# Rebalancing of the first layer norm, the transposed-input reassembly and the residual step over the Pool, Scalar, Vector and SP queues

A Trainium2 kernel in raw Bass, reviewed for correctness before it was run.

## The reference

~~~python
import numpy as np
import jax
import jax.numpy as jnp
def _softmax(x, axis=-1):
    return jax.nn.softmax(x, axis=axis)
def _gelu(x):
    return jax.nn.gelu(x, approximate=True)
def _silu(x):
    return jax.nn.silu(x)
def _sigmoid(x):
    return jax.nn.sigmoid(x)
def _layernorm(x, axis=-1, eps=1e-05):
    m = jnp.mean(x, axis=axis, keepdims=True)
    v = jnp.var(x, axis=axis, keepdims=True)
    return (x - m) / jnp.sqrt(v + eps)
def _scatter_add(tgt, idx, src, axis=0):
    return tgt.at[idx].add(src)
def _segment_sum(src, seg, n):
    return jax.ops.segment_sum(src, seg, n)
kernel_name = 'mk_seq_preln_d1_jaxref_r2_7b48f2'
def setup_inputs(seed: int=0):
    np.random.seed(seed)
    _w = jnp.asarray
    def _L0_attn_setup():
        import jax, jax.numpy as jnp
        import numpy as np
        D_MODEL = 512
        D_STATE = 128
        key = jax.random.key(seed)
        ks = jax.random.split(key, 16)
        dm, ds = (D_MODEL, D_STATE)
        def lin(kw, kb, out_f, in_f):
            bound = 1.0 / np.sqrt(in_f)
            W = jax.random.uniform(kw, (out_f, in_f), jnp.float32, -bound, bound)
            b = jax.random.uniform(kb, (out_f,), jnp.float32, -bound, bound)
            return (W, b)
        x = jax.random.normal(ks[0], (8, 1024, dm), jnp.float32)
        A = jax.random.normal(ks[1], (ds, ds), jnp.float32) * 0.05
        B_w, B_b = lin(ks[2], ks[3], ds, dm)
        C_w, C_b = lin(ks[4], ks[5], dm, ds)
        D_w, D_b = lin(ks[6], ks[7], dm, dm)
        s_w1, s_b1 = lin(ks[8], ks[9], dm // 2, dm)
        s_w2, s_b2 = lin(ks[10], ks[11], ds, dm // 2)
        g_w, g_b = lin(ks[12], ks[13], dm, dm)
        return {'x': x, 'A': A, 'B_w': B_w, 'B_b': B_b, 'C_w': C_w, 'C_b': C_b, 'D_w': D_w, 'D_b': D_b, 's_w1': s_w1, 's_b1': s_b1, 's_w2': s_w2, 's_b2': s_b2, 'g_w': g_w, 'g_b': g_b}
    _L0_attn_in = _L0_attn_setup()
    def _L0_ffn_setup():
        import jax, jax.numpy as jnp
        import numpy as np
        B, S, H, E = (2, 4096, 512, 8)
        SCALE = 0.5
        key = jax.random.key(seed)
        k1, k2 = jax.random.split(key)
        x = jax.random.normal(k1, (B, S, H), dtype=jnp.float32)
        gate_w = jax.random.normal(k2, (E, H), dtype=jnp.float32) * 0.02
        coeff = SCALE * (1.0 + 0.05 * jnp.arange(E, dtype=jnp.float32))
        expert_w = coeff[:, None, None] * jnp.eye(H, dtype=jnp.float32)
        return {'x': x, 'gate_w': gate_w, 'expert_w': expert_w}
    _L0_ffn_in = _L0_ffn_setup()
    _d = {'L0_attn_x': _L0_attn_in['x'], 'L0_attn_A': _L0_attn_in['A'], 'L0_attn_B_w': _L0_attn_in['B_w'], 'L0_attn_B_b': _L0_attn_in['B_b'], 'L0_attn_C_w': _L0_attn_in['C_w'], 'L0_attn_C_b': _L0_attn_in['C_b'], 'L0_attn_D_w': _L0_attn_in['D_w'], 'L0_attn_D_b': _L0_attn_in['D_b'], 'L0_attn_s_w1': _L0_attn_in['s_w1'], 'L0_attn_s_b1': _L0_attn_in['s_b1'], 'L0_attn_s_w2': _L0_attn_in['s_w2'], 'L0_attn_s_b2': _L0_attn_in['s_b2'], 'L0_attn_g_w': _L0_attn_in['g_w'], 'L0_attn_g_b': _L0_attn_in['g_b'], 'L0_ffn_gate_w': _L0_ffn_in['gate_w'], 'L0_ffn_expert_w': _L0_ffn_in['expert_w']}
    _x0 = _d['L0_attn_x']
    _d['L0_attn_x'] = jax.random.normal(jax.random.fold_in(jax.random.key(seed), 1), (2, 4096, 512), dtype=_x0.dtype)
    del _x0
    return _d
def reference(L0_attn_x, L0_attn_A, L0_attn_B_w, L0_attn_B_b, L0_attn_C_w, L0_attn_C_b, L0_attn_D_w, L0_attn_D_b, L0_attn_s_w1, L0_attn_s_b1, L0_attn_s_w2, L0_attn_s_b2, L0_attn_g_w, L0_attn_g_b, L0_ffn_gate_w, L0_ffn_expert_w):
    def _L0_attn_ref(x, A, B_w, B_b, C_w, C_b, D_w, D_b, s_w1, s_b1, s_w2, s_b2, g_w, g_b):
        import jax, jax.numpy as jnp
        import numpy as np
        D_MODEL = 512
        D_STATE = 128
        s = jax.nn.sigmoid(jax.nn.silu(jnp.einsum('btd,hd->bth', x, s_w1) + s_b1) @ s_w2.T + s_b2)
        Bt = jnp.einsum('btd,sd->bts', x, B_w) + B_b
        u = Bt * s
        h0 = jnp.zeros((x.shape[0], A.shape[0]), x.dtype)
        def step(h, u_t):
            h = h @ A.T + u_t
            return (h, h)
        _, hs = jax.lax.scan(step, h0, jnp.swapaxes(u, 0, 1))
        hs = jnp.swapaxes(hs, 0, 1)
        y = jnp.einsum('bts,ds->btd', hs, C_w) + C_b + jnp.einsum('btd,ed->bte', x, D_w) + D_b
        gate = jax.nn.sigmoid(jnp.einsum('btd,ed->bte', x, g_w) + g_b)
        return y * gate
    def _L0_ffn_ref(x, gate_w, expert_w):
        import jax, jax.numpy as jnp
        import numpy as np
        B, S, H, E = (2, 4096, 512, 8)
        SCALE = 0.5
        scores = jnp.einsum('bsh,eh->bse', x, gate_w)
        chosen = jnp.argmax(scores, axis=-1)
        onehot = jax.nn.one_hot(chosen, gate_w.shape[0], dtype=x.dtype)
        expert_out = jnp.einsum('bsh,efh->bsef', x, expert_w)
        return x + jnp.einsum('bsef,bse->bsf', expert_out, onehot)
    x = L0_attn_x
    x = x + _L0_attn_ref(_layernorm(x, axis=-1), L0_attn_A, L0_attn_B_w, L0_attn_B_b, L0_attn_C_w, L0_attn_C_b, L0_attn_D_w, L0_attn_D_b, L0_attn_s_w1, L0_attn_s_b1, L0_attn_s_w2, L0_attn_s_b2, L0_attn_g_w, L0_attn_g_b)
    x = x + _L0_ffn_ref(_layernorm(x, axis=-1), L0_ffn_gate_w, L0_ffn_expert_w)
    return x
_drawn_inputs = setup_inputs
def setup_inputs(seed=0):
    import zlib
    import numpy as np
    out = dict(_drawn_inputs(seed))
    spreads = {}
    factors = {'L0_attn_B_b': 8.0,
     'L0_attn_D_b': 4.368,
     'L0_attn_s_w1': 6.165,
     'L0_attn_s_b1': 46.174,
     'L0_attn_s_w2': 6.0,
     'L0_attn_s_b2': 64.0,
     'L0_attn_g_b': 8.0}
    for name, (base, spread) in spreads.items():
        noise = np.random.default_rng([zlib.crc32(name.encode()), seed]).standard_normal(out[name].shape)
        drawn = base * np.exp(spread * noise) if base else spread * noise
        out[name] = jnp.asarray(drawn.astype(out[name].dtype))
    for name, factor in factors.items():
        out[name] = (out[name] * factor).astype(out[name].dtype)
    return out
~~~

## The kernel before

This version passed the check below.

Parts that the change does not touch are left out, as marked.

~~~python
import concourse.bass as bass
from concourse import mybir
from contextlib import ExitStack
def preln_ssm_moe_kernel(nc, x, A, B_w, B_b, C_w, C_b, D_w, D_b, s_w1, s_b1, s_w2, s_b2, g_w, g_b,
                         gate_w, expert_w, out):
    f32, f32r, bf16 = mybir.dt.float32, mybir.dt.float32r, mybir.dt.bfloat16
    i32, u16 = mybir.dt.int32, mybir.dt.uint16
    ALU, ACT, AX = mybir.AluOpType, mybir.ActivationFunctionType, mybir.AxisListType
    P = 128
    NB, S, D = x.shape
    NS = A.shape[0]
    DH = s_w1.shape[0]
    E = expert_w.shape[0]
    KD, KH = D // P, DH // P
    EPS = 1e-5
    TB = 512
    SB = TB // NB
    NT = TB // P
    NBLK = NB * S // TB
    LASTB = NBLK - 1
    J = 2
    PAIRS = SB // J
    CW = PAIRS * NB
    CH = PAIRS // 2
    CHUNK = 2 * J
    LEVELS = [2 ** i for i in range((CH - 1).bit_length())]
    NSTEP = 3 + len(LEVELS) + 1
    POWERS = [1, J] + [CHUNK * o for o in LEVELS]
    RW = D + 4
    SHIFT, RSTD, TID = D, D + 1, D + 2
    REG = NB * S + P
    DUMMY = E * REG
    SLOTS = NB * S // P + E - 1
    OOB = NB * S
    RING = 3
    M, R = 2 * NT, NT
    FULL = SLOTS // M
    LOOSE = 3
    EARLY = ((NBLK - 2) * TB // P - (E - 1)) // M
    FIRST = EARLY * M
    TABLE = max(FIRST, SLOTS - FIRST)
    AT_ONCE = 3
    MIXED = LOOSE * M
    QUAD = P // NT
    SC_RANK, SC_COUNT, SC_TURN = P, P + NT * E, 2 * P
    x_t = [x[n].rearrange("(b t p) d -> b p t d", t=SB // P, p=P) for n in range(NB)]
    out_rows = out.rearrange("n s d -> (n s) d")
    turned_w = nc.dram_tensor("turned_experts", (E, P, 2 * KD * D), f32, kind="Internal").ap()
    routed = nc.dram_tensor("routed_rows", (DUMMY + P, RW), f32, kind="Internal").ap()
# ... lines 50 to 52 left out
    with ExitStack() as keep:
        def psum(name):
            return keep.enter_context(nc.psum_tensor(name, [P, 512], f32))
        def sem(name):
            return keep.enter_context(nc.semaphore(name))
        def kb(name, shape, dt=f32):
            return keep.enter_context(nc.sbuf_tensor(name, shape, dt))
        Y = [psum(f"y{i}") for i in range(NT)]
        G, TP, SA, SC = psum("gates"), psum("turned"), psum("scan"), psum("scores")
        XT_BANKS = [SA, TP, G, SC]
# ... lines 63 to 104 left out
        with ExitStack() as main:
            def sb(name, shape, dt=f32):
                return main.enter_context(nc.sbuf_tensor(name, shape, dt))
# ... lines 108 to 126 left out
        with ExitStack() as later:
            def at(name, shape, dt=f32r):
                return later.enter_context(nc.sbuf_tensor(name, shape, dt))
            late = at("last_x1T_late_hi", [P, KD, 2 * P]), at("last_x1T_late_lo", [P, KD, 2 * P])
            at("unused_columns", [P, NT, RW - D], f32)
            x2L = [(at("last_x1T_hi", [P, KD, 2 * P]), at("last_x1T_lo", [P, KD, 2 * P])), late]
            We = at("experts", [P, E, 2, KD, D])
        first_of, last_of = (z[:, :, j, :] for j in range(J))
        middle, end = (last_of.rearrange("p (c a) n -> p a c n", a=2)[:, a] for a in range(2))
        powT, powP = yb[:].rearrange("p t d -> p (t d)"), gate[:].rearrange("p t d -> p (t d)")
        raw_C, raw_A, raw_gate = powT[:, 10 * NS:14 * NS], powT[:, 14 * NS:15 * NS], powP[0:E, 8 * NS:8 * NS + D]
        S_ = {}
        for name in ("first_half_loaded bias_loaded cols_loaded A_loaded s1_loaded aux_loaded xin_loaded consts_made consts2_made pad_made ident_made "
                     "bias_sum w_turned w_hi w_lo pow_psum pow_copied pow_hi pow_lo "
                     "gate_stats gate_mean gate_centred stats1 mv1_ready ve1_ready rstd1_ready neg1_ready shift1_ready xn_ready xn_late xT_psum x_halves joined xT_hi xT_lo "
                     "s1_psum s1_sig silu_ready silu_hi silu_lo bt_psum s2_psum sel_ready "
                     "scan_psum scan_part scan_sum scan_hi scan_lo down_psum h_sum h_last h_hi h_lo u_ready carry_ready "
                     "g_psum g_sum gate_ready y_psum yb_ready gated x1_ready "
                     "stats2 mv2_ready ve2_ready rstd2_ready negm2_ready shift_ready x2T_psum x2T_hi x2T_lo "
                     "scoresT_psum scoresT_ready scores_psum scores_ready top_ready sig_warm hit_ready cand_ready best_ready onehot_ready "
                     "rank_psum pos_ready picked_ready run_ready dest_ready ids_ready ends_ready pad_sent "
                     "x1_halves x1_joined experts_in table_step slot_iota_made expert_table need_table row_table "
                     "slot_norm slot_turned slot_hi slot_lo slot_psum slot_ids odd_norm odd_halves odd_joined slot_result").split():
            S_[name] = sem(name)
        w_loaded, w_flip, w_sent = ([sem(f"expert_{what}{j}") for j in range(2)] for what in ("loaded", "flip", "sent"))
        w_halved, w_joined, w_high, w_low, w_ident = ([sem(f"expert_{what}{j}") for j in range(2)]
                                                      for what in ("halved", "joined", "high", "low", "with_identity"))
        odd_flip = [sem("odd_flip0"), sem("odd_flip1")]
        raw_loaded = [sem(f"raw_loaded{r}") for r in range(RING)]
        x_turned = [sem("x_turned_even"), sem("x_turned_odd")]
        x1_turned = [sem("x1_turned_third"), sem("x1_turned_fourth")]
        xres_loaded = [sem("xres_loaded_even"), sem("xres_loaded_odd")]
# ... lines 159 to 171 left out
        def in_pairs(t, cols=CW):
            return t[:, 0:cols].rearrange("p (c n) -> p c n", n=NB)
        def planes(tile):
            return tile.bitcast(u16).rearrange("p (d h) -> p h d", h=2)
        def turn_of(b, i):
            return NT * (b - 1) + i
        def turned_rows(b, i):
            return x2L[2 * i // NT] if b == LASTB else x2T if i < NT // 2 else x2T_late
        JOBS = []
# ... lines 181 to 194 left out
        RAW_NEED = [32, 16, 16]
        PREP_BANKS, POW_BANK = Y[:NT - 1], Y[NT - 1]
        JOB_LOAD = ([(S_["s1_loaded"], 16)] * KD + [(raw_loaded[0], RAW_NEED[0])] * 2
# ... lines 198 to 202 left out
        PK = [1] + [2 ** i for i in range(1, POWERS[-1].bit_length() - 1)]
# ... lines 204 to 209 left out
        ROUNDS = [[("T", 1, 0, 0)], [("T", 2, 1, 1), ("P", 2, 1, 1)],
# ... lines 211 to 213 left out
        COPIED = [sum(len(done) for done in ROUNDS[:n]) for n in range(len(ROUNDS) + 1)]
        STAGES = [[("pow", 0), ("pow", 1), ("pow", 2), ("job", 0), ("pow", 3), ("job", 1), ("job", 2), ("pow", 4)]
# ... lines 216 to 226 left out
        def turn_bank(b, i):
            return ((SA, G) if b == LASTB else (TP, Y[NT - 1]))[i % 2]
        def by_dma(b, i):
            return 0 < b < LASTB - 1 and i >= NT // 2
        def x1_on_pe(b, i):
# ... lines 232 to 253 left out
        def _(sp):
            def load_x(b, n):
                if b == 1:
                    sp.wait_ge(S_["xT_psum"], NT)
                elif b > 1:
                    sp.wait_ge(S_["x_halves"], turn_of(b - 1, 2 * n + 1) + 1)
                sp.dma_start(xin[:, 2 * n:2 * n + 2, :], x_t[n][b]).then_inc(S_["xin_loaded"], 16)
            def flip(b, i):
                n = turn_of(b, i)
                sp.wait_ge(S_["x_halves"], n + 1)
                wait(sp, S_["joined"], n - 1)
                sp.dma_start_transpose(flipped[n % 2][:], halves[n % 2][:]).then_inc(x_turned[n % 2], 16)
            def load_residual(b, q, turn):
                wait(sp, rows_sent[q], 16 * NT * turn)
                for n in range(NB):
                    sp.dma_start(xrow[q][:, 2 * n:2 * n + 2, 0:D], x_t[n][b]).then_inc(xres_loaded[q], 16)
            for n, loaded in enumerate((S_["first_half_loaded"], S_["xin_loaded"])):
                sp.dma_start(xin[:, 2 * n:2 * n + 2, :], x_t[n][0]).then_inc(loaded, 16)
            sp.dma_start(raw[:, 0, 0:KH], s_w1.rearrange("(f p) d -> p f d", p=P)).then_inc(S_["s1_loaded"], 16)
            sp.dma_start(raw[:, 0, 2], B_w).then_inc(raw_loaded[0], 16)
# ... lines 274 to 311 left out
            for b in range(NBLK):
                last = b == LASTB
                if last:
                    sp.wait_ge(S_["joined"], NT * LASTB)
                    take_expert(0)
                if b > 0:
# ... lines 318 to 324 left out
                if last:
                    sp.wait_ge(S_["bt_psum"], NBLK)
                    sp.wait_ge(S_["silu_lo"], KH * NBLK)
                    take_expert(1)
                    sp.wait_ge(S_["s2_psum"], NBLK)
                    sp.wait_ge(S_["scan_lo"], NSTEP * LASTB + 1)
                    sp.wait_ge(S_["xT_lo"], NT * NBLK)
                    take_expert(2)
                    for j in range(2):
                        store_piece(LASTB, j)
                if by_dma(b - 1, NT - 1):
                    for j in range(2):
                        sp.wait_ge(S_["x1_halves"], 2 * (b - 2) + j + 1)
                        sp.dma_start_transpose(x1_flipped[j], x1_halves[j]).then_inc(x1_turned[j], 16)
                for n in range(NB):
                    if not last:
                        flip(b + 1, 2 * n)
                        flip(b + 1, 2 * n + 1)
                    if b + 2 < NBLK:
                        load_x(b + 2, n)
                    if n == 0 and b > 1:
                        load_residual(b, b % 2, b // 2)
                if 0 < b < LASTB:
                    store_piece(b, 0)
                elif b == 0:
                    for j in range(2):
                        flip_piece(0, j)
                        load_piece(1, j)
            def load_slot(s, m):
# ... lines 354 to 416 left out
        def _(pool):
# ... lines 418 to 422 left out
            for ins in made:
                ins.then_inc(S_["consts_made"], 1)
            pool.wait_ge(S_["consts_made"], len(made))
            nc.gpsimd.affine_select(out=ident[:], in_=ident[:], compare_op=ALU.not_equal, fill=1.0, base=0,
                                    pattern=[[-1, P]], channel_multiplier=1).then_inc(S_["ident_made"], 1)
            nc.gpsimd.affine_select(out=tri[:], in_=tri[:], compare_op=ALU.is_gt, fill=0.0, base=0,
                                    pattern=[[1, P]], channel_multiplier=-1).then_inc(S_["consts2_made"], 1)
            for tile, pattern, mult in ((run[:], [[REG, E]], 0), (e_iota[:], [[0, NT], [1, E]], 0),
                                        (slot_iota[:], [[1, TABLE]], 0)):
                nc.gpsimd.iota(tile, pattern=pattern, base=0, channel_multiplier=mult,
                               allow_small_or_imprecise_dtypes=True).then_inc(S_["consts2_made"], 1)
            nc.gpsimd.memset(padrow[:].bitcast(i32)[:, TID:TID + 1], OOB).then_inc(S_["pad_made"], 1)
            for q in range(2):
                nc.gpsimd.iota(xrow[q][:].bitcast(i32)[:, :, TID].rearrange("p (n t) -> p n t", n=NB),
                               pattern=[[S, NB], [P, SB // P]], base=(q - 2) * SB,
                               channel_multiplier=1).then_inc(S_["ids_ready"], 1)
            def rstd1(b):
                counted_waits(pool, (S_["mv1_ready"], b + 1))
                nc.gpsimd.tensor_scalar(ve1[:], mv1[:, :, 1], EPS, None, ALU.add).then_inc(S_["ve1_ready"], 1)
                pool.wait_ge(S_["ve1_ready"], b + 1)
                if b > 0:
                    pool.wait_ge(S_["xn_ready"], NT + NT // 2 * (b - 1))
                    wait(pool, S_["xn_late"], NT // 2 * (b - 1))
                nc.gpsimd.tensor_tensor(rs1[:], ve1[:], mhalf[:], ALU.pow).then_inc(S_["rstd1_ready"], 1)
                counted_waits(pool, (S_["shift1_ready"], b))
                nc.gpsimd.tensor_scalar(neg1[:], mv1[:, :, 0], -1.0, None, ALU.mult).then_inc(S_["neg1_ready"], 1)
                counted_waits(pool, (S_["neg1_ready"], b + 1), (S_["rstd1_ready"], b + 1))
                nc.gpsimd.tensor_tensor(shift1[:], neg1[:], rs1[:], ALU.mult).then_inc(S_["shift1_ready"], 1)
            def residual(b, q):
                pool.wait_ge(xres_loaded[q], 16 * NB * (b // 2 + 1))
                for i in range(NT):
                    pool.wait_ge(S_["gate_ready"], NT * b + i + 1)
                    pool.wait_ge(S_["yb_ready"], NT * b + i + 1)
                    for part in (slice(0, D // 2), slice(D // 2, D)):
                        ins = nc.gpsimd.tensor_tensor(yb[:, i, part], yb[:, i, part], gate[:, i, part], ALU.mult)
                    ins.then_inc(S_["gated"], 1)
                    pool.wait_ge(S_["gated"], NT * b + i + 1)
                    for part in (slice(0, D // 2), slice(D // 2, D)):
                        ins = nc.gpsimd.tensor_tensor(xrow[q][:, i, part], xrow[q][:, i, part], yb[:, i, part], ALU.add)
                    ins.then_inc(S_["x1_ready"], 1)
            def rstd2(b, q):
                row_i = xrow[q][:].bitcast(i32)[:, :, TID]
                counted_waits(pool, (S_["mv2_ready"], b + 1))
                nc.gpsimd.tensor_scalar(ve2[:], mv2[:, :, 1], EPS, None, ALU.add).then_inc(S_["ve2_ready"], 1)
                pool.wait_ge(S_["ve2_ready"], b + 1)
                nc.gpsimd.tensor_tensor(xrow[q][:, :, RSTD], ve2[:], mhalf[:], ALU.pow).then_inc(S_["rstd2_ready"], 1)
                counted_waits(pool, (S_["shift_ready"], b))
                nc.gpsimd.tensor_scalar(negm2[:], mv2[:, :, 0], -1.0, None, ALU.mult).then_inc(S_["negm2_ready"], 1)
                counted_waits(pool, (S_["rstd2_ready"], b + 1), (S_["negm2_ready"], b + 1))
                nc.gpsimd.tensor_tensor(xrow[q][:, :, SHIFT], negm2[:], xrow[q][:, :, RSTD], ALU.mult
                                        ).then_inc(S_["shift_ready"], 1)
                counted_waits(pool, (S_["ids_ready"], b + 2))
                nc.gpsimd.tensor_scalar(row_i, row_i, float(2 * SB), None, ALU.add).then_inc(S_["ids_ready"], 1)
            def scatter(b, q, tiles=range(NT)):
                counted_waits(pool, (S_["dest_ready"], b + 1), (S_["shift_ready"], b + 1),
                              (S_["ids_ready"], b + 3))
                for i in tiles:
                    nc.gpsimd.indirect_dma_start(
                        out=routed, out_offset=bass.IndirectOffsetOnAxis(ap=dest[q][:, i:i + 1], axis=0),
                        in_=xrow[q][:, i, :], in_offset=None).then_inc(rows_sent[q], 16)
            def add_identity(b, j):
                f = expert_piece(b, j)[1]
                pool.wait_ge(w_loaded[j], 16 * (b + 1))
                part = w_raw[j][:, f * P:(f + 1) * P]
                nc.gpsimd.tensor_tensor(part, part, ident[:], ALU.add).then_inc(w_ident[j], 1)
            def normalise_late(b, i):
                pool.wait_ge(S_["shift1_ready"], b + 1)
                nc.gpsimd.tensor_scalar(xin[:, i, :], xin[:, i, :], rs1[:, i:i + 1], shift1[:, i:i + 1],
                                        ALU.mult, ALU.add).then_inc(S_["xn_late"], 1)
            def body(b, q):
                if b > 0:
                    residual(b - 1, 1 - q)
                if b < LASTB:
                    rstd1(b + 1)
                if b >= 2:
                    scatter(b - 2, q)
                if 0 < b < LASTB:
                    for j in range(2):
                        add_identity(b + 1, j)
                if b < LASTB:
                    normalise_late(b + 1, 2)
                    normalise_late(b + 1, 3)
                if b > 0:
                    rstd2(b - 1, 1 - q)
            rstd1(0)
            for b in range(NBLK):
                body(b, b % 2)
            scatter(LASTB - 1, 0)
            def slot_rows_of(s, m, turn):
                r, rturn = kept(s, m, turn)
                counted_waits(pool, (row_loaded[m], 16 * (turn + 1)), (out_sent[r], 16 * rturn))
                nc.gpsimd.tensor_copy(ids[r][:], rows[m].bitcast(i32)[:, TID:TID + 1]).then_inc(S_["slot_ids"], 1)
            def slot_store(s, r):
                counted_waits(pool, (S_["slot_result"], s + 1), (S_["slot_ids"], s + 1))
                nc.gpsimd.indirect_dma_start(
                    out=out_rows, out_offset=bass.IndirectOffsetOnAxis(ap=ids[r][:, 0:1], axis=0),
                    in_=res[r], in_offset=None, bounds_check=OOB - 1, oob_is_err=False
# ... lines 520 to 537 left out
        def _(act):
# ... lines 539 to 578 left out
                    at = (2 * pair + i) * QUAD
                    ins = nc.scalar.activation(scT[at:at + 2 * E, :], score_bank(b)[0:2 * E, SC_TURN + i * P:SC_TURN + (i + 1) * P],
                                               ACT.Copy)
                ins.then_inc(S_["scoresT_ready"], 1)
            def gates(b, i):
                act.wait_ge(S_["g_sum"], NT * b + i + 1)
                nc.scalar.activation(gate[:, i, :], gate[:, i, :], ACT.Sigmoid).then_inc(S_["gate_ready"], 1)
            def normalise1(b, i):
                act.wait_ge(S_["shift1_ready"], b + 1)
                nc.scalar.activation(xin[:, i, :], xin[:, i, :], ACT.Identity, bias=shift1[:, i:i + 1],
                                     scale=rs1[:, i:i + 1]).then_inc(S_["xn_ready"], 1)
            def halve(b, i):
                n = turn_of(b, i)
                if i < NT // 2:
                    normalise1(b, i)
                    act.wait_ge(S_["xn_ready"], NT + NT // 2 * (b - 1) + i + 1)
                else:
                    act.wait_ge(S_["xn_late"], NT // 2 * (b - 2) + i + 1)
                wait(act, x_turned[n % 2], 16 * (n // 2))
                nc.scalar.activation(halves[n % 2][:].rearrange("p (h d) -> p h d", h=2), planes(xin[:, i, :]), ACT.Copy
                                     ).then_inc(S_["x_halves"], 1)
            def halve_piece(b, j):
                act.wait_ge(w_ident[j], b + 1)
                wait(act, w_flip[j], 16 * b)
                nc.scalar.activation(w_halves[j].rearrange("p (h d) -> p h d", h=2), planes(w_raw[j]), ACT.Copy
                                     ).then_inc(w_halved[j], 1)
            def join_piece(b, j):
                act.wait_ge(w_flip[j], 16 * (b + 1))
                wait(act, w_low[j], b)
                nc.scalar.activation(planes(w_whole[j].rearrange("p k t -> p (k t)")),
                                     w_flipped[j].rearrange("p (h k) t -> p h (k t)", h=2), ACT.Copy
                                     ).then_inc(w_joined[j], 1)
                act.wait_ge(w_joined[j], b + 1)
                wait(act, w_sent[j], 16 * b)
                nc.scalar.activation(w_parts[j][:, 0], w_whole[j], ACT.Copy).then_inc(w_high[j], 1)
            def join(b, i):
                n = turn_of(b, i)
                act.wait_ge(x_turned[n % 2], 16 * (n // 2 + 1))
                if n > 1:
                    act.wait_ge(S_["xT_lo"], NT + n - 1)
                nc.scalar.activation(planes(joined[n % 2][:].rearrange("p k t -> p (k t)")),
                                     flipped[n % 2][:].rearrange("p (h k) t -> p h (k t)", h=2), ACT.Copy
                                     ).then_inc(S_["joined"], 1)
            def high(b, i):
                act.wait_ge(S_["joined"], turn_of(b, i) + 1)
                act.wait_ge(S_["g_psum"], NT * (b - 1) + i + 1)
                nc.scalar.activation(xT[0][:, :, i * P:(i + 1) * P], joined[turn_of(b, i) % 2][:], ACT.Copy
                                     ).then_inc(S_["xT_hi"], 1)
            def body(b):
                tail = b > 0
# ... lines 629 to 634 left out
                else:
                    for i in range(NT):
                        act.wait_ge(S_["xT_psum"], i + 1)
                        nc.scalar.activation(xT[0][:, :, i * P:(i + 1) * P], by_block(XT_BANKS[i]), ACT.Copy
                                             ).then_inc(S_["xT_hi"], 1)
                    prep(1)
                for m in range(KH):
# ... lines 642 to 658 left out
                    prep(2 + KH)
                    powers_hi()
                act.wait_ge(S_["s2_psum"], b + 1)
                nc.scalar.activation(sel[:], SC[:], ACT.Sigmoid, bias=b2[:]).then_inc(S_["sel_ready"], 1)
                if tail:
                    tail_hi(b - 1, 0)
                    tail_hi(b - 1, 1)
                if b == 1:
                    halve_piece(1, 0)
                    halve_piece(1, 1)
                if dma:
                    halve_x1(b - 1, 2)
                    halve_x1(b - 1, 3)
                if ahead:
                    halve(b + 1, 0)
                    halve(b + 1, 1)
                else:
                    join_piece(b, 0)
                    join_piece(b, 1)
                if tail and not dma:
                    tail_hi(b - 1, 2)
                    tail_hi(b - 1, 3)
                if tail:
                    scoresT(b - 1, 0)
                if dma:
                    for i in range(2, NT):
                        join_x1(b - 1, i)
                        tail_hi(b - 1, i)
                if tail and ahead:
                    join_piece(b, 0)
                if ahead:
# ... lines 690 to 701 left out
                if ahead:
                    high(b + 1, 1)
                    halve(b + 1, 3)
                    if not dma:
                        join(b + 1, 2)
                act.wait_ge(S_["scan_lo"], NSTEP * (b + 1))
                for half, h in zip(zp, hT):
                    ins = nc.scalar.activation(h[:, :, J - 1, :], in_pairs(half), ACT.Copy)
                ins.then_inc(S_["h_last"], 1)
                gates(b, 2)
                act.wait_ge(S_["h_sum"], b + 1)
                nc.scalar.activation(hT[0][:, :, 0, :], first_of, ACT.Copy).then_inc(S_["h_hi"], 1)
                if ahead:
                    if dma:
                        join(b + 1, 2)
                    high(b + 1, 2)
                    join(b + 1, 3)
                if not tail:
                    halve_piece(0, 0)
                    halve_piece(0, 1)
            for b in range(NBLK):
                body(b)
            def slot_hi(s, m, turn):
                act.wait_ge(S_["slot_turned"], on_pe(s, m, turn))
                wait(act, S_["slot_psum"], s - 1)
                bank = (TP, SC)[m % 2]
                nc.scalar.activation(x2T[0][:, :, m % 2 * P:(m % 2 + 1) * P], by_block(bank), ACT.Copy).then_inc(S_["slot_hi"], 1)
            def slot_norm(s, m, turn):
                act.wait_ge(row_loaded[m], 16 * (turn + 1))
                wait(act, S_["slot_turned"], on_pe(s, m, turn) - (1 if not isinstance(s, int) or s >= MIXED else 2))
                nc.scalar.activation(rnorm[m % 2], rows[m][:, 0:D], ACT.Identity, bias=rows[m][:, SHIFT:SHIFT + 1],
                                     scale=rows[m][:, RSTD:RSTD + 1]).then_inc(S_["slot_norm"], 1)
# ... lines 734 to 787 left out
        def _(dve):
            def ln1_stats(b, i):
                if b == 0 and i == 0:
                    dve.wait_ge(S_["first_half_loaded"], 16)
                elif b == 0 and i == 2 or b > 0 and i == 0:
                    dve.wait_ge(S_["xin_loaded"], 16 * (NB * b + 1))
                nc.vector.bn_stats(st1[:, i, :], xin[:, i, :]).then_inc(S_["stats1"], 1)
            def ln1_mv(b):
                counted_waits(dve, (S_["stats1"], NT * (b + 1)), (S_["rstd1_ready"], b), (S_["neg1_ready"], b))
                for i in range(NT):
                    ins = nc.vector.bn_aggr(mv1[:, i, :], st1[:, i, :])
                ins.then_inc(S_["mv1_ready"], 1)
            def normalise_first():
                dve.wait_ge(S_["rstd1_ready"], 1)
                dve.wait_ge(S_["mv1_ready"], 1)
                for i in range(NT):
                    nc.vector.tensor_scalar(xin[:, i, :], xin[:, i, :], mv1[:, i, 0:1], rs1[:, i:i + 1],
                                            ALU.subtract, ALU.mult).then_inc(S_["xn_ready"], 1)
            def prep(stage):
                for n in [n for what, n in STAGES[stage] if what == "job"]:
# ... lines 808 to 816 left out
            def centre_gate():
                dve.wait_ge(S_["aux_loaded"], 32)
                nc.vector.bn_stats(gstat[:], raw_gate).then_inc(S_["gate_stats"], 1)
                dve.wait_ge(S_["gate_stats"], 1)
                nc.vector.bn_aggr(gmean[:], gstat[:]).then_inc(S_["gate_mean"], 1)
                dve.wait_ge(S_["gate_mean"], 1)
                nc.vector.tensor_scalar(raw_gate, raw_gate, gmean[:, 0:1], None, ALU.subtract
                                        ).then_inc(S_["gate_centred"], 1)
            def powers_lo():
                dve.wait_ge(S_["pow_hi"], 1)
# ... lines 827 to 898 left out
            def place(b, q, turn):
# ... lines 900 to 904 left out
                dve.wait_ge(S_["pos_ready"], b + 1)
                nc.vector.tensor_tensor(picked[:], pos[:], onehot[:, 0:NT, :], ALU.mult).then_inc(S_["picked_ready"], 1)
                nc.vector.tensor_tensor(run[:], score_bank(b)[:, SC_COUNT:SC_COUNT + E], run[:], ALU.add
                                        ).then_inc(S_["run_ready"], 1)
# ... lines 909 to 929 left out
            def slot_experts(first, n):
# ... lines 931 to 934 left out
                nc.vector.tensor_scalar(slot_expert[:, first:first + n], slot_e[:, 0:n], float(E - 1), float(2 * D * KD),
                                        ALU.min, ALU.mult).then_inc(S_["expert_table"], 1)
            def slot_rows(first, n):
                wide = [1, n, E]
# ... lines 939 to 962 left out
            def silu_product(b, m):
                dve.wait_ge(S_["s1_sig"], KH * b + m + 1)
                nc.vector.scalar_tensor_tensor((TP, G)[m][:], (TP, G)[m][:], b1[:, m:m + 1], silu[:, m, :],
                                               ALU.add, ALU.mult).then_inc(S_["silu_ready"], 1)
            def u_in_pairs(b):
                dve.wait_ge(S_["sel_ready"], b + 1)
# ... lines 969 to 984 left out
                part = w_raw[j][:, f * P:(f + 1) * P]
                nc.vector.tensor_tensor(part, part, ident[:], ALU.add).then_inc(w_ident[j], 1)
            def low_piece(b, j):
                dve.wait_ge(w_high[j], b + 1)
                nc.vector.tensor_tensor(w_parts[j][:, 1], w_whole[j], w_parts[j][:, 0].bitcast(f32), ALU.subtract
                                        ).then_inc(w_low[j], 1)
            def low(b, i):
                dve.wait_ge(S_["xT_hi"], NT * b + i + 1)
                src = joined[turn_of(b, i) % 2][:] if b > 0 else by_block(XT_BANKS[i])
                nc.vector.tensor_tensor(xT[1][:, :, i * P:(i + 1) * P], src,
                                        xT[0][:, :, i * P:(i + 1) * P].bitcast(f32), ALU.subtract
                                        ).then_inc(S_["xT_lo"], 1)
            def body(b, q, turn):
                tail, ahead = b > 0, b < LASTB
                dma = by_dma(b - 1, NT - 1)
                old, oldq, oldturn = b - 1, 1 - q, turn - (1 - q)
                if tail:
                    low(b, NT - 1)
                    y_biased(old)
                else:
                    for i in range(NT):
                        low(0, i)
                    prep(1)
                    dve.wait_ge(S_["bias_loaded"], 48)
                    nc.vector.tensor_tensor(bias_y[:], bias_y[:], bias_c[:], ALU.add).then_inc(S_["bias_sum"], 1)
                    centre_gate()
                if ahead and tail:
                    ln1_stats(b + 1, 0)
                    ln1_stats(b + 1, 1)
# ... lines 1014 to 1090 left out
                nc.vector.tensor_copy(carried[:], SA[:, CW - NB:CW]).then_inc(S_["carry_ready"], 1)
                nc.vector.tensor_tensor(first_of[:, 1:], in_pairs(SA, CW - NB), first_of[:, 1:], ALU.add
                                        ).then_inc(S_["h_sum"], 1)
                if tail:
                    choose(old)
                dve.wait_ge(S_["h_hi"], b + 1)
                nc.vector.tensor_tensor(hT[1][:, :, 0, :], first_of, hT[0][:, :, 0, :].bitcast(f32), ALU.subtract
                                        ).then_inc(S_["h_lo"], 1)
                if ahead:
                    low(b + 1, 1)
                if tail:
                    place(old, oldq, oldturn)
                    if dma:
                        low_piece(b, 0)
                    else:
                        ln2_stats(old, oldq, 3)
                if ahead:
                    low(b + 1, 2)
                if tail:
                    ln2_mv(old)
                if not ahead:
                    slot_needs(LOOSE * M)
                gate_sum(b, 3)
            dve.wait_ge(S_["cols_loaded"], 16 * (KH + 2))
            dve.wait_ge(S_["consts2_made"], 4)
            for b in range(NBLK):
                body(b, b % 2, b // 2)
            def residual(i):
                dve.wait_ge(xres_loaded[1], 16 * NB * (LASTB // 2 + 1))
                dve.wait_ge(S_["gate_ready"], NT * LASTB + i + 1)
                dve.wait_ge(S_["yb_ready"], NT * LASTB + i + 1)
                nc.vector.tensor_tensor(yb[:, i, :], yb[:, i, :], gate[:, i, :], ALU.mult).then_inc(S_["gated"], 1)
                dve.wait_ge(S_["gated"], NT * LASTB + i + 1)
                nc.vector.tensor_tensor(xrow[1][:, i, 0:D], xrow[1][:, i, 0:D], yb[:, i, :], ALU.add
# ... lines 1125 to 1198 left out
        def _(pe):
# ... lines 1200 to 1203 left out
            WARM = [0, 3, 5, 0, 0]
# ... lines 1205 to 1248 left out
            def y_dense(b, i, *ks):
                if 0 in ks:
                    wait(pe, S_["yb_ready"], NT * (b - 1) + i + 1)
                    if i == NT - 1:
                        wait(pe, S_["x2T_lo"], NT * (b - 1) + 2 if by_dma(b - 1, NT - 1) else NT * b)
                dense(Y[i], i, DwT, ks, False)
            def y_state(b):
# ... lines 1256 to 1275 left out
            SCORE_ORDER = [(0, k) for k in range(KD - 1)] + [(1, k) for k in range(KD)] + [(0, KD - 1)]
# ... lines 1277 to 1327 left out
            def body(b, q):
# ... lines 1329 to 1331 left out
                else:
                    for i in range(NT):
                        pe.wait_ge(S_["xn_ready"], i + 1)
                        for k in range(KD):
                            ins = nc.tensor.transpose(XT_BANKS[i][:, k * P:(k + 1) * P],
                                                      xin[:, i, k * P:(k + 1) * P], ident[:])
                        ins.then_inc(S_["xT_psum"], 1)
                    prep(1)
                    pe.wait_ge(S_["w_lo"], KD + 2)
                    pe.wait_ge(S_["xT_lo"], 2)
                for m in range(KH):
                    if m == 0:
                        wait(pe, S_["x2T_lo"], NT * (b - 1))
                    else:
                        wait(pe, S_["g_sum"], NT * b)
                    pe.wait_ge(S_["xT_hi"], NT * (b + 1))
                    for k in range(KD):
                        for h in s1T:
                            nc.tensor.matmul((TP, G)[m][:], h[:, k, m * P:(m + 1) * P], xT[0][:, k, :],
                                             start=(k == 0 and h is s1T[0]), stop=False)
                    pe.wait_ge(S_["xT_lo"], NT * (b + 1))
                    for k in range(KD):
                        ins = nc.tensor.matmul((TP, G)[m][:], s1T[0][:, k, m * P:(m + 1) * P], xT[1][:, k, :],
# ... lines 1355 to 1530 left out
_INS = ["x", "A", "B_w", "B_b", "C_w", "C_b", "D_w", "D_b", "s_w1", "s_b1", "s_w2", "s_b2", "g_w", "g_b"]
_NAMES = ["L0_attn_" + n for n in _INS] + ["L0_ffn_gate_w", "L0_ffn_expert_w"]
def kernel(**inputs):
# ... lines 1534 to 1538 left out
    for name in _NAMES:
        a = np.ascontiguousarray(inputs[name])
        arrays[name] = a
        args.append(nc.dram_tensor(name, a.shape, mybir.dt.from_np(a.dtype), kind="ExternalInput").ap())
    shape = arrays["L0_attn_x"].shape
    args.append(nc.dram_tensor("out", shape, mybir.dt.float32, kind="ExternalOutput").ap())
# ... lines 1545 to 1548 left out
~~~

## The change

The change shortens the path that prepares the next block's transposed input. All four tiles are now normalised on the Scalar engine, and the Pool engine computes the next block's scale and shift before the last residual tile. The first input flip is issued between the two x1 transposes. The fourth tile's two 16-bit planes are rejoined on the Vector engine instead of the Scalar engine.

~~~diff
--- before.py
+++ after.py
@@ -137,9 +137,9 @@
         raw_C, raw_A, raw_gate = powT[:, 10 * NS:14 * NS], powT[:, 14 * NS:15 * NS], powP[0:E, 8 * NS:8 * NS + D]
         S_ = {}
         for name in ("first_half_loaded bias_loaded cols_loaded A_loaded s1_loaded aux_loaded xin_loaded consts_made consts2_made pad_made ident_made "
                      "bias_sum w_turned w_hi w_lo pow_psum pow_copied pow_hi pow_lo "
-                     "gate_stats gate_mean gate_centred stats1 mv1_ready ve1_ready rstd1_ready neg1_ready shift1_ready xn_ready xn_late xT_psum x_halves joined xT_hi xT_lo "
+                     "gate_stats gate_mean gate_centred stats1 mv1_ready ve1_ready rstd1_ready neg1_ready shift1_ready xn_ready xT_psum x_halves joined xT_hi xT_lo "
                      "s1_psum s1_sig silu_ready silu_hi silu_lo bt_psum s2_psum sel_ready "
                      "scan_psum scan_part scan_sum scan_hi scan_lo down_psum h_sum h_last h_hi h_lo u_ready carry_ready "
                      "g_psum g_sum gate_ready y_psum yb_ready gated x1_ready "
                      "stats2 mv2_ready ve2_ready rstd2_ready negm2_ready shift_ready x2T_psum x2T_hi x2T_lo "
@@ -335,11 +335,14 @@
                 if by_dma(b - 1, NT - 1):
                     for j in range(2):
                         sp.wait_ge(S_["x1_halves"], 2 * (b - 2) + j + 1)
                         sp.dma_start_transpose(x1_flipped[j], x1_halves[j]).then_inc(x1_turned[j], 16)
+                        if j == 0:
+                            flip(b + 1, 0)
                 for n in range(NB):
                     if not last:
-                        flip(b + 1, 2 * n)
+                        if n > 0 or not by_dma(b - 1, NT - 1):
+                            flip(b + 1, 2 * n)
                         flip(b + 1, 2 * n + 1)
                     if b + 2 < NBLK:
                         load_x(b + 2, n)
                     if n == 0 and b > 1:
@@ -439,19 +442,17 @@
             def rstd1(b):
                 counted_waits(pool, (S_["mv1_ready"], b + 1))
                 nc.gpsimd.tensor_scalar(ve1[:], mv1[:, :, 1], EPS, None, ALU.add).then_inc(S_["ve1_ready"], 1)
                 pool.wait_ge(S_["ve1_ready"], b + 1)
-                if b > 0:
-                    pool.wait_ge(S_["xn_ready"], NT + NT // 2 * (b - 1))
-                    wait(pool, S_["xn_late"], NT // 2 * (b - 1))
+                wait(pool, S_["xn_ready"], NT * b)
                 nc.gpsimd.tensor_tensor(rs1[:], ve1[:], mhalf[:], ALU.pow).then_inc(S_["rstd1_ready"], 1)
                 counted_waits(pool, (S_["shift1_ready"], b))
                 nc.gpsimd.tensor_scalar(neg1[:], mv1[:, :, 0], -1.0, None, ALU.mult).then_inc(S_["neg1_ready"], 1)
                 counted_waits(pool, (S_["neg1_ready"], b + 1), (S_["rstd1_ready"], b + 1))
                 nc.gpsimd.tensor_tensor(shift1[:], neg1[:], rs1[:], ALU.mult).then_inc(S_["shift1_ready"], 1)
-            def residual(b, q):
+            def residual(b, q, tiles):
                 pool.wait_ge(xres_loaded[q], 16 * NB * (b // 2 + 1))
-                for i in range(NT):
+                for i in tiles:
                     pool.wait_ge(S_["gate_ready"], NT * b + i + 1)
                     pool.wait_ge(S_["yb_ready"], NT * b + i + 1)
                     for part in (slice(0, D // 2), slice(D // 2, D)):
                         ins = nc.gpsimd.tensor_tensor(yb[:, i, part], yb[:, i, part], gate[:, i, part], ALU.mult)
@@ -484,25 +485,20 @@
                 f = expert_piece(b, j)[1]
                 pool.wait_ge(w_loaded[j], 16 * (b + 1))
                 part = w_raw[j][:, f * P:(f + 1) * P]
                 nc.gpsimd.tensor_tensor(part, part, ident[:], ALU.add).then_inc(w_ident[j], 1)
-            def normalise_late(b, i):
-                pool.wait_ge(S_["shift1_ready"], b + 1)
-                nc.gpsimd.tensor_scalar(xin[:, i, :], xin[:, i, :], rs1[:, i:i + 1], shift1[:, i:i + 1],
-                                        ALU.mult, ALU.add).then_inc(S_["xn_late"], 1)
             def body(b, q):
                 if b > 0:
-                    residual(b - 1, 1 - q)
+                    residual(b - 1, 1 - q, range(NT - 1))
                 if b < LASTB:
                     rstd1(b + 1)
+                if b > 0:
+                    residual(b - 1, 1 - q, range(NT - 1, NT))
                 if b >= 2:
                     scatter(b - 2, q)
                 if 0 < b < LASTB:
                     for j in range(2):
                         add_identity(b + 1, j)
-                if b < LASTB:
-                    normalise_late(b + 1, 2)
-                    normalise_late(b + 1, 3)
                 if b > 0:
                     rstd2(b - 1, 1 - q)
             rstd1(0)
             for b in range(NBLK):
@@ -587,14 +583,11 @@
                 act.wait_ge(S_["shift1_ready"], b + 1)
                 nc.scalar.activation(xin[:, i, :], xin[:, i, :], ACT.Identity, bias=shift1[:, i:i + 1],
                                      scale=rs1[:, i:i + 1]).then_inc(S_["xn_ready"], 1)
             def halve(b, i):
+                normalise1(b, i)
                 n = turn_of(b, i)
-                if i < NT // 2:
-                    normalise1(b, i)
-                    act.wait_ge(S_["xn_ready"], NT + NT // 2 * (b - 1) + i + 1)
-                else:
-                    act.wait_ge(S_["xn_late"], NT // 2 * (b - 2) + i + 1)
+                act.wait_ge(S_["xn_ready"], NT * b + i + 1)
                 wait(act, x_turned[n % 2], 16 * (n // 2))
                 nc.scalar.activation(halves[n % 2][:].rearrange("p (h d) -> p h d", h=2), planes(xin[:, i, :]), ACT.Copy
                                      ).then_inc(S_["x_halves"], 1)
             def halve_piece(b, j):
@@ -667,11 +660,13 @@
                     halve_piece(1, 0)
                     halve_piece(1, 1)
                 if dma:
                     halve_x1(b - 1, 2)
+                if ahead:
+                    halve(b + 1, 0)
+                if dma:
                     halve_x1(b - 1, 3)
                 if ahead:
-                    halve(b + 1, 0)
                     halve(b + 1, 1)
                 else:
                     join_piece(b, 0)
                     join_piece(b, 1)
@@ -714,9 +709,8 @@
                 if ahead:
                     if dma:
                         join(b + 1, 2)
                     high(b + 1, 2)
-                    join(b + 1, 3)
                 if not tail:
                     halve_piece(0, 0)
                     halve_piece(0, 1)
             for b in range(NBLK):
@@ -993,8 +987,15 @@
                 src = joined[turn_of(b, i) % 2][:] if b > 0 else by_block(XT_BANKS[i])
                 nc.vector.tensor_tensor(xT[1][:, :, i * P:(i + 1) * P], src,
                                         xT[0][:, :, i * P:(i + 1) * P].bitcast(f32), ALU.subtract
                                         ).then_inc(S_["xT_lo"], 1)
+            def join(b, i):
+                n = turn_of(b, i)
+                dve.wait_ge(x_turned[n % 2], 16 * (n // 2 + 1))
+                dve.wait_ge(S_["joined"], n)
+                nc.vector.tensor_copy(planes(joined[n % 2][:].rearrange("p k t -> p (k t)")),
+                                      flipped[n % 2][:].rearrange("p (h k) t -> p h (k t)", h=2)
+                                      ).then_inc(S_["joined"], 1)
             def body(b, q, turn):
                 tail, ahead = b > 0, b < LASTB
                 dma = by_dma(b - 1, NT - 1)
                 old, oldq, oldturn = b - 1, 1 - q, turn - (1 - q)
@@ -1099,8 +1100,11 @@
                 if ahead:
                     low(b + 1, 1)
                 if tail:
                     place(old, oldq, oldturn)
+                if ahead:
+                    join(b + 1, 3)
+                if tail:
                     if dma:
                         low_piece(b, 0)
                     else:
                         ln2_stats(old, oldq, 3)
~~~

## The check

The check is the build for the chip, then a run in the instruction-level simulator with its race detector on. The run must end, and the outputs must be finite and agree with the reference within bounds. The ways it can end:

A. it passes
B. a data race: two accesses to the same memory (SBUF, PSUM or DRAM) that nothing orders, a PSUM bank conflict among them
C. a semaphore race: a wait that different increments can meet, or an increment or clear that is not ordered with a wait and can change what the wait sees
D. deadlock or hang: instructions wait on each other for ever, whether the build finds the cycle, the simulator stops, or the run times out
E. NaN or inf turns up in an output or on the way
F. wrong values: finite, but they differ from the reference by more than the check allows
G. a read of memory that was never written or still holds another tile's data, or an access out of bounds
H. the build refuses the kernel: no space, an operand or instruction that the hardware rules do not allow, or a check of the builder such as low-precision accumulation
I. the chip stops the program with an error

## The review, before the run

**`joined` buffers and semaphore (riskiest).** `joined` now has two incrementing engines. With n = 4(b-1)+i, the Vector `join` waits `dve.wait_ge(S_["joined"], n)`, so the Scalar joins 0..2 come first. The next Scalar join is tile 0 of the following block. It comes after `high(b, 3)`, which must run before that block's s1 matmuls because PE waits `xT_hi >= NT*(b+1)`. `high` itself waits `joined >= turn+1`, so the increments are totally ordered. SP's `wait(sp, S_["joined"], n - 1)` therefore still has one meaning.

**`joined[1]` reuse.** Tile 3 overwrites what tile 1 left.
- Scalar's `high(b+1,1)` read is ordered, because Vector's `low(b+1,1)` waited on `xT_hi`.
- Vector's own `low(b+1,1)` read precedes the write in program order, but the old guard `xT_lo >= NT+n-1` is gone.
- For b >= 1, `place` sits between them and waits on `pos_ready`, a later Vector increment, so the read has completed.
- For b = 0 there is no `place`. The new waits are `x_turned[1] >= 32` and `joined >= 3`, and neither implies that `low(1,1)` finished. `join(1,2)` only waited for `xT_lo >= 5`, which is `low(1,0)`.
- What remains there is a write after a read on one in-order streaming engine. The stale case the Trainium skill's VectorE page measures is a read after a write. This place deserves the least trust.

**`flipped`.** The Vector read follows the full `x_turned` count. The next flip into the same slot, n+2, waits for `joined >= n+1`, which includes the Vector increment. This is safe.

**Read after write of `joined[1]`.** `low(b+1,3)` waits on `xT_hi` from `high(b+1,3)`, which waits on `joined`. This is safe.

**`xn_ready`.** Block 0 gives 4 from `normalise_first`, and each later block gives 4 from Scalar.
- `halve` waits `NT*b+i+1`. For block 1, tile 3 that is 8, which matches.
- `rstd1(b)` waits `NT*b`, so every normalisation that reads the old `rs1` and `shift1` is done.
- The engine handover is ordered: Scalar needs `shift1_ready >= 2`, and Pool produces that only after `xn_ready >= 4`.

**`xin`.** Normalise and halve are both on Scalar, with an `xn_ready` wait between them. `load_x` still waits on `x_halves`. This is safe.

**SP and Scalar order, b = 2..14.** SP takes x1 third, `flip(b+1,0)`, x1 fourth, `flip(b+1,1)`. Scalar produces `halve_x1(2)`, `halve(0)`, `halve_x1(3)`, `halve(1)`. The orders match. For b = 0 and 1, `flip(b+1,0)` is issued in the old loop, and no flip is doubled or lost. `by_dma` is false for the last block, so `flip(LASTB+1, ...)` never appears. All these transposes stay on SP.

**Pool order.** `residual` covers tiles 0..2, then `rstd1(b+1)`, then tile 3. A cycle would need Vector to wait for `x1_ready` of tile 3 before `ln1_mv(b+1)`. The first two `ln1_stats` are at the top of the body. The visible `ln2_stats(old, oldq, 3)` of the non-DMA path comes after the scan. The DMA path's placement is not shown, so a small doubt remains.

**Vector blocking at `join(b+1,3)`.** It needs Scalar's `join(b+1,2)` and SP's `flip(b+1,3)`. These lead to `halve(b+1,3)`, `rstd1(b+1)`, `scatter(b-2)` and the `h_sum` increment. None of them needs `low_piece`, `low(b+1,2)`, `ln2_mv` or `gate_sum(b,3)`, which follow the join. At b = 0, `halve_piece` and `flip_piece` come after the flips. No cycle was found.

**Last block.** `take_expert(0)` waits `joined >= 60`. This now covers Vector through `join(15,3)` and Scalar through `join(15,2)`, which includes `halve(15,3)`. Only `high(15,2)` drops out. It touches `joined` and `xT`, and the old wait did not cover `low(15,2)`'s read of the same data either.

**Numerics and legality.** The u16 copy is exact in fp32, and the shapes match the Scalar version. Using Scalar Identity for tiles 2 and 3 changes only rounding; argmax near-ties carry a small risk.

Chances: A 66%, B 18%, C 4%, D 7%, E 1%, F 2%, G 1%, H 1%, I 0%.

Forecast: A

## The result

The version failed with a data race.

~~~text
RaceCondition: Single-core race (core 0)
WRITE(joined1) without proper synchronization with prior op READ(joined1) which is DVE instruction #98, but this WRITE is only synchronized with DVE instructions through #96.
Prior Instruction I-5756 : DVE TensorTensor wait:S[xT_hi]>=6 out=[dt.float32r@xT_lo_set+128:[[2048, 128], [512, 4], [1, 128]]] in=[dt.float32@joined1_set:[[512, 128], [1, 512]], dt.float32@xT_hi_set+128:[[2048, 128], [512, 4], [1, 128]]] op=AluOpType.subtract  update:S[xT_lo]++1
Current Instruction I-5759 : DVE TensorCopy wait:S[joined]>=3 out=[dt.uint16@joined1_set:[[1024, 128], [1, 2], [2, 512]]] in=[dt.uint16@flipped1_set:[[1024, 128], [1, 1024]]]  update:S[joined]++1
~~~

## The repair

A later version passed the same check. Against the failing version:

~~~diff
--- before.py
+++ after.py
@@ -986,18 +986,19 @@
                 dve.wait_ge(S_["xT_hi"], NT * b + i + 1)
                 src = joined[turn_of(b, i) % 2][:] if b > 0 else by_block(XT_BANKS[i])
                 nc.vector.tensor_tensor(xT[1][:, :, i * P:(i + 1) * P], src,
                                         xT[0][:, :, i * P:(i + 1) * P].bitcast(f32), ALU.subtract
                                         ).then_inc(S_["xT_lo"], 1)
             def join(b, i):
                 n = turn_of(b, i)
                 dve.wait_ge(x_turned[n % 2], 16 * (n // 2 + 1))
                 dve.wait_ge(S_["joined"], n)
+                dve.wait_ge(S_["xT_lo"], NT + n - 1)
                 nc.vector.tensor_copy(planes(joined[n % 2][:].rearrange("p k t -> p (k t)")),
                                       flipped[n % 2][:].rearrange("p (h k) t -> p h (k t)", h=2)
                                       ).then_inc(S_["joined"], 1)
             def body(b, q, turn):
                 tail, ahead = b > 0, b < LASTB
                 dma = by_dma(b - 1, NT - 1)
                 old, oldq, oldturn = b - 1, 1 - q, turn - (1 - q)
                 if tail:
                     low(b, NT - 1)
~~~

## Why

**The fault.** `joined[n % 2]` has two slots, and tile 3 reuses the slot of tile 1. The change moved the writer of tile 3 from the Scalar queue to the Vector queue. The Scalar `join` held its write with

`if n > 1:` / `act.wait_ge(S_["xT_lo"], NT + n - 1)`

The new Vector `join` has two other waits and no wait on `xT_lo`:

`dve.wait_ge(x_turned[n % 2], 16 * (n // 2 + 1))`
`dve.wait_ge(S_["joined"], n)`

**The arithmetic.** In the Vector `body(0)`, `tail` is false and `ahead` is true. `low(b + 1, 1)` is `low(1, 1)`; it waits for `xT_hi` at `NT*1 + 1 + 1` = 6 and reads `joined[turn_of(1, 1) % 2]` = `joined[1]`. That is the message's TensorTensor with `wait:S[xT_hi]>=6`. `place` is skipped, so the next Vector data operation is `join(1, 3)`. There n = 3, so it waits for `x_turned[1]` at 32 and `joined` at 3, and writes `joined[1]`. That is the message's TensorCopy with `wait:S[joined]>=3`.

**What those waits prove.**
- `joined >= 3` includes Scalar's `join(1, 2)`, whose own wait is `xT_lo >= 5`. Block 0 supplies four counts and `low(1, 0)` the fifth.
- `x_turned[1] >= 32` includes `flip(1, 3)`, which waited for `x_halves` at 4 and `joined` at 2.
- Neither asks for the sixth `xT_lo`, the one that `low(1, 1)` raises on completion.

The message says the write is ordered only with Vector instructions through #96, while the read is #98. The printed order fits. Before `low(1, 1)` stands the `h_lo` subtraction, and before that the `h_sum` addition. Vector's `h_hi` wait proves the `h_sum` addition finished, because Scalar waited for `h_sum` first. Reading #96 as `h_sum` and #97 as `h_lo` is an inference from that order. So the checker does not take Vector program order as ordering this write after that read.

**The repair.** It is one line:

`dve.wait_ge(S_["xT_lo"], NT + n - 1)`

For n = 3 it asks for 6, exactly the increment of `low(1, 1)`. In general `join(b+1, 3)` has n = 4b + 3 and asks for 4(b+1) + 2, which is `low(b+1, 1)`. That instruction stands earlier in the same Vector queue, so the wait cannot hold up its own producer. The wait tests completion of the conflicting read, so it orders the two accesses rather than hiding them from the checker. It restores the condition that the Scalar version had.

**What has nothing to do with it.** The merged `xn_ready` count, the split Pool `residual`, the earlier `flip(b + 1, 0)` and the interleaved `halve` and `halve_x1` calls are all unchanged in the version that passed. So is the choice of Vector for tile 3's join.

**Not settled.** The report is for the block-0 trip. Later trips run `place` between the read and the write, and it contains `dve.wait_ge(S_["pos_ready"], b + 1)`. Whether that alone would satisfy the checker was not run by itself, since the repair adds the wait on every trip.

## On a chip

The evidence does not settle it: the two accesses are a read and then an overwrite on one Vector queue, and the Trainium skill's VectorE page measures stale data only for a same-engine read after a write. If the copy did overtake the read, `low(1, 1)` would subtract from tile 3's words and spoil the low part of tile 1 in `xT[1]`.

## The review in hindsight

The review found the exact pair. It saw that the `xT_lo` guard was gone, that block 0 has no `place` in between, and that "neither implies that `low(1,1)` finished". It called this the place that deserves the least trust, then chose A with B at 18%.

The sentence "What remains there is a write after a read on one in-order streaming engine." is true; the step that went wrong is the weight put on it. The forecast took program order on one engine as probably enough for the race detector in that case. The page it leaned on measures the opposite order of access; it does not declare a write after a read ordered.

The code itself pointed the other way. Pool's `rstd1` holds `counted_waits(pool, (S_["shift1_ready"], b))` before rewriting `neg1`. The only printed reader of `neg1` is Pool's own `shift1` product, so the kernel already waits for a same-engine read before an overwrite.

Nothing in the runs contradicts the remaining sections: the later version kept those parts and passed. The review's claim that `pos_ready` covers the read for b >= 1 was not tested by itself.

## What to carry to other kernels

When a producer moves to another engine, list every wait of the old version and name the access each one protected. Drop none because its compute reader now sits in the same Vector queue: this race detector reported even a Vector write after a Vector read that no wait or explicit drain ordered. Check the first trip separately, since steps skipped there may hold the only intervening wait.
